# A change to a kernel

A Trainium2 kernel in raw Bass. Each change is traced through the code before it is run; then its result is given, and at the end why.

## The inputs

The reference program's inputs, by name, type and shape:

~~~text
x: float32 [4, 512, 512]
ctx_1024: float32 [4, 512, 256]
g_xattn: float32 [1]
g_ffn: float32 [1]
L0_xattn_Wq: float32 [128, 256]
L0_xattn_bq: float32 [128]
L0_xattn_Wk: float32 [128, 256]
L0_xattn_bk: float32 [128]
L0_ffn_router_w: float32 [8, 512]
L0_ffn_shared_gate: float32 [352, 512]
L0_ffn_shared_up: float32 [352, 512]
L0_ffn_shared_down: float32 [512, 352]
L0_ffn_w_gate: float32 [8, 352, 512]
L0_ffn_w_up: float32 [8, 352, 512]
L0_ffn_w_down: float32 [8, 512, 352]
~~~

## The kernel

This version passes the check below. Parts that the changes do not touch are left out, as marked.

~~~python
from contextlib import ExitStack
import concourse.bass as bass
from concourse import mybir
ALU = mybir.AluOpType
ACT = mybir.ActivationFunctionType
AX = mybir.AxisListType
F32 = mybir.dt.float32
F32R = mybir.dt.float32r
BF16 = mybir.dt.bfloat16
U32 = mybir.dt.uint32
P = 128
EPS = 1e-5
TAKEN = 1e30
TOP = 2
def at_least(eng, sem, n):
    if n > 0:
        eng.wait_ge(sem, n)
def gated_block(nc, x, xT, ctxT, small, wqk, sguT, sdT, wguT, wdT, out):
    NB, L, N = x.shape
    C = ctxT.shape[1]
    D = wqk.shape[3]
    E = wguT.shape[0]
    I = sdT.shape[0]
    LT, NT, CT = L // P, N // P, C // P
    KI = [P, P, I - 2 * P]
    IT = len(KI)
    TT = NB * LT
    TOK = TT * P
    ROW = N // 2 + 2
    DST, WT = N // 2, N // 2 + 1
    GU = 2 * I + E
    REG = P + TOK
    NE = (TOK * TOP + (P - 1) * E) // P
    SLOTS = 4
    NQ = (NE + 2) // SLOTS + 1
    last_b = NB - 1
    HOT = 9
    ORDER = [IT - 1] + list(range(IT - 1))
    Z_BANK = [4, 5, 2, 3]
    DOWN_BANK = [6, 7, 0, 1]
    LAST_K = IT - 1
    xg = nc.dram_tensor("xg", (E * REG + P, ROW), U32, kind="Internal").ap()
    z = nc.dram_tensor("z", (TOP * TOK + NE * P, N), BF16, kind="Internal").ap()
    with ExitStack() as ctx:
        def sb(name, shape, dt=F32):
            return ctx.enter_context(nc.sbuf_tensor(name, shape, dt))
        def sem(name):
            return ctx.enter_context(nc.semaphore(name))
        bank = [ctx.enter_context(nc.psum_tensor(f"bank{i}", [P, 512], F32)) for i in range(8)]
# ... lines 50 to 52 left out
        bq_sb, bk_sb, g_sb = small_sb[:, 0:1], small_sb[:, 1:2], small_sb[:, 2:4]
        tg = sb("tg", [P, 3])
        less_mean = sb("less_mean", [P, 1])
# ... lines 56 to 74 left out
        nmx = sb("nmx", [P, LT])
        den = sb("den", [P, LT])
        rden = sb("rden", [P, LT])
# ... lines 78 to 89 left out
        before = sb("before", [P, E, LT])
# ... lines 91 to 108 left out
        warm = sb("warm", [P, 1])
        acc = sb("acc", [P, TT, N])
        KP = NT // 2
# ... lines 112 to 129 left out
        (cx1,), cx1_end = place((("cx1", [P, CT, L], F32),), hT_end)
# ... lines 131 to 134 left out
        (xT_raw, cx, wqk_sb, q_hi, q_lo, k_hi, k_lo, prob, xT_hi, xT_lo, probT_hi, probT_lo, lnr2), _end = place((
            ("xT_raw", [P, NT, L], F32), ("cx", [P, CT, L], F32), ("wqk_sb", [P, CT, 2, D], F32),
            ("q_hi", [P, L], F32R), ("q_lo", [P, L], F32R), ("k_hi", [P, L], F32R), ("k_lo", [P, L], F32R),
            ("prob", [P, LT, L], F32), ("xT_hi", [P, NT, L], F32R), ("xT_lo", [P, NT, L], F32R),
            ("probT_hi", [P, NT, L], F32R), ("probT_lo", [P, NT, L], F32R), ("lnr2", [P, LT, N], F32)), att)
# ... lines 140 to 166 left out
        def wgu(k, e, lo, n):
            return wgu_lo[:, k, e, lo:lo + n] if k < KP else wgu_hi[:, k - KP, e, lo:lo + n]
        s = {n: sem(n) for n in (
            "ctx_in ctx1_in w_in small_in sgu_in sd_in wgu_in wgu2_in wd_in const gates split_hi split_lo "
            "stat1 var1 rstd1 stat2 var2 rstd2 coef ln2 proj qhi qlo t2 lnThi lnTlo xThi xTlo probT probTlo eng nmax expd rden prb tp "
            "xmm x1 base lgcopy lgT lgshift rexp pick order weight rank place placed scat rowsb rowsb2 sgate sup sigd hid hhi hlo dm shared "
            "sent packed xT_in padrows padout tabs cxt xev cgu csig ch ct cev cy yev dchain pchain hot zsum comb outd").split()}
        s_xl = [sem(f"xt_in{i}") for i in range(SLOTS)]
# ... lines 175 to 177 left out
        X_IN = [sem(f"x_in{b}") for b in range(NB)]
        def sup_at(b, c):
            return {(last_b, 0): IT * last_b, (last_b - 1, 2): IT * last_b + 1}.get((b, c), IT * b + c + 1)
        def gate_bank(b, c):
            if b == last_b:
                return bank[2 if c == 1 else 0]
            return bank[0 if c == 1 else 2]
        def up_bank(b, c):
            return bank[1 if c == 1 or (b == last_b - 1 and c == 2) else 3]
        def down_bank(b, j):
            return bank[DOWN_BANK[j] if b == last_b else 6 + j % 2]
        def lnT(b):
            return (probT_hi, probT_lo) if b == last_b else (lnT_hi, lnT_lo)
        def logit_bank(b):
            return bank[{last_b: 4, last_b - 1: 1}.get(b, 7)]
        def rank_bank(b):
            return bank[{last_b: 5, last_b - 1: 0}.get(b, 6)]
        QK_BANK = 0
        energy_bank = lambda b, j: bank[4 + j] if b == 0 else bank[j % 2 + (6 if b == 1 and j >= 2 else 0)]
        turn_bank = lambda first, j: bank[(2 if first else 4) + j % 2]
        ln2_bank = lambda b, j: bank[(4, 5, 2, 3)[j]] if b == 0 else turn_bank(False, j)
        hot = wgu_lo[:, 0, 0, 0:512]
        CONSTS = 18 + 2 * SLOTS - 1
        block = ctx.enter_context(nc.Block())
        @block.sync
        def _(sp):
            def load_x(b):
                sp.dma_start(acc[:, LT * b:LT * (b + 1), :], x[b].rearrange("(j p) n -> p j n", p=P)).then_inc(X_IN[b], 16)
            def load_ctx(b):
                dst, done = (cx1, "ctx1_in") if b == 1 else (cx, "ctx_in")
                sp.dma_start(dst[:], ctxT[b].rearrange("(k p) l -> p k l", p=P)).then_inc(s[done], 16)
            def load_xT(b):
                sp.dma_start(xT_raw[:], xT[b].rearrange("(k p) l -> p k l", p=P)).then_inc(s["xT_in"], 16)
            load_ctx(0)
            sp.dma_start(wqk_sb[:], wqk).then_inc(s["w_in"], 16)
            load_xT(0)
            load_ctx(1)
            load_x(0)
            sp.dma_start(sgu_raw[:], sguT.rearrange("(k p) i -> p k i", p=P)).then_inc(s["sgu_in"], 16)
            for k in range(IT):
                sp.dma_start(sd_raw[0:KI[k], k, :], sdT[k * P:k * P + KI[k], :]).then_inc(s["sd_in"], 16)
            sp.wait_ge(s["padrows"], 1)
            for e in range(E + 1):
                sp.dma_start(xg[e * REG:e * REG + P, :], padr[:]).then_inc(s["padout"], 16)
            for b in range(1, NB):
                if b > 1:
                    sp.wait_ge(s["proj"], 2 * b)
                    load_ctx(b)
                sp.wait_ge(s["xThi"], b)
                sp.wait_ge(s["xTlo"], b)
                load_xT(b)
                load_x(b)
# ... lines 230 to 247 left out
            def load_za(b):
                sp.dma_start(za[:, LT * b:LT * (b + 1)], zt[0, :, LT * b:LT * (b + 1)]).then_inc(s_za[b], 16)
# ... lines 250 to 275 left out
            nc.gpsimd.tensor_copy(identb[:], ident[:]).then_inc(s["const"], 1)
            def iota(t, pattern, base, mult=0):
                nc.gpsimd.iota(t, pattern, base=base, channel_multiplier=mult,
                               allow_small_or_imprecise_dtypes=True).then_inc(s["const"], 1)
# ... lines 280 to 300 left out
            def gate(c):
                return tg[:, c:c + 1].to_broadcast([P, LT])
# ... lines 303 to 305 left out
                nc.gpsimd.tensor_tensor(rs[0][:], rs[0][:], gate(0), ALU.mult).then_inc(s["rstd1"], 1)
            def factors2(b):
                pool.wait_ge(s["var2"], b + 1)
                nc.gpsimd.tensor_tensor(rs[1][:], ve[1][:], half[:], ALU.pow).then_inc(s["rstd2"], 1)
# ... lines 310 to 315 left out
                nc.gpsimd.tensor_tensor(drop[:], drop[:], mv[1][:, :, 0], ALU.mult).then_inc(s["coef"], 1)
# ... lines 317 to 319 left out
                nc.gpsimd.tensor_tensor(xT_lo[:], xT_raw[:], xT_hi[:].bitcast(F32), ALU.subtract).then_inc(s["xTlo"], 1)
            pool.wait_ge(s["xT_in"], 16)
            nc.gpsimd.tensor_copy(xT_hi[:], xT_raw[:]).then_inc(s["xThi"], 1)
# ... lines 323 to 326 left out
            nc.gpsimd.tensor_tensor(sgu_lo[:], sgu_raw[:], sgu_hi[:].bitcast(F32), ALU.subtract).then_inc(s["split_lo"], 1)
# ... lines 328 to 398 left out
        def _(pe):
            def turn(src, dst):
                for k in range(NT):
                    mm = pe.transpose(dst[:, k * P:(k + 1) * P], src[:, k * P:(k + 1) * P], ident[:])
                return mm
            def three(dst, a_hi, a_lo, b_hi, b_lo, first, last_):
                pe.matmul(dst, a_lo, b_hi, start=first, stop=False)
                pe.matmul(dst, a_hi, b_lo, start=False, stop=False)
                return pe.matmul(dst, a_hi, b_hi, start=False, stop=last_)
            def project(b, n):
                if b == 1:
                    pe.wait_ge(s["ctx1_in"], 16)
                else:
                    pe.wait_ge(s["ctx_in"], 16 * max(b, 1))
                if b == 1:
                    pe.wait_ge(s["qlo"], n + 1)
                elif b:
                    pe.wait_ge(s["hid"], IT * (b - 2) + 2)
                for k in range(CT):
                    mm = pe.matmul(bank[QK_BANK + n][:, :], wqk_sb[:, k, n, :], (cx1 if b == 1 else cx)[:, k, :], start=(k == 0), stop=(k == CT - 1))
                mm.then_inc(s["proj"], 1)
            def energy(b, j):
                if b == 0 or j < 2:
                    pe.wait_ge(s["qlo"], 2 * (b + 1))
                elif b == 1:
                    pe.wait_ge(s["x1"], j + 1)
                else:
                    pe.wait_ge(s["expd"], LT * b + j - 1)
                tok = slice(j * P, (j + 1) * P)
                three(energy_bank(b, j)[:, :], q_hi[:, tok], q_lo[:, tok], k_hi[:], k_lo[:], True, True).then_inc(s["eng"], 1)
            def turn_prob(b, j):
                pe.wait_ge(s["prb"], LT * b + j + 1)
                if j >= 2:
                    pe.wait_ge(s["probTlo"], LT * b + j - 1)
                elif b:
                    pe.wait_ge(s["lnTlo"], LT * (b - 1) + j + 3)
                turn(prob[:, j], turn_bank(b == 0, j)).then_inc(s["tp"], 1)
            def mix(b, rows=range(LT)):
                pe.wait_ge(s["probTlo"], LT * (b + 1))
                pe.wait_ge(s["xTlo"], b + 1)
                for j in rows:
                    if j >= 2:
                        pe.wait_ge(s["x1"], LT * b + j - 1)
                    elif b == last_b:
                        pe.wait_ge(s["shared"], LT * (b - 2) + j + 3)
                    elif b:
                        pe.wait_ge(s["place"], b)
                    for k in range(NT):
                        mm = three(bank[6 + j % 2][:, :], xT_hi[:, k, j * P:(j + 1) * P], xT_lo[:, k, j * P:(j + 1) * P],
                                   probT_hi[:, k, :], probT_lo[:, k, :], k == 0, k == NT - 1)
                    mm.then_inc(s["xmm"], 1)
            def turn_ln2(b, j):
                pe.wait_ge(s["ln2"], LT * b + j + 1)
                if b == 0:
                    pe.wait_ge(s["probTlo"], LT)
                elif j >= 2:
                    pe.wait_ge(s["lnTlo"], LT * b + j - 1)
                else:
                    pe.wait_ge(s["probTlo"], LT * b + j + 3)
                turn(lnr2[:, j], ln2_bank(b, j)).then_inc(s["t2"], 1)
            def turn_logits(b):
                pe.wait_ge(s["lgcopy"], b + 1)
                if b == last_b:
                    pe.wait_ge(s["lnTlo"], TT)
                elif b == last_b - 1:
                    pe.wait_ge(s["expd"], TT)
                elif b:
                    pe.wait_ge(s["shared"], LT * b)
                else:
                    pe.wait_ge(s["expd"], LT * 2)
                for j in range(LT):
                    mm = pe.transpose(logit_bank(b)[:, j * E:(j + 1) * E], lgT[:, j * P:(j + 1) * P], ident[0:E, 0:E])
                mm.then_inc(s["lgT"], 1)
            def rank(b):
                pe.wait_ge(s["pick"], b + 1)
# ... lines 474 to 476 left out
            def wide_shared(b, c, half_, ks=range(NT)):
                row = ORDER[c]
                m = KI[row] + (E if half_ and row == IT - 1 else 0)
                dst = (gate_bank, up_bank)[half_](b, c)
                hi, lo = lnT(b)
                if b == 0 and c == 0:
                    pe.wait_ge(s["split_lo"], 1)
                pe.wait_ge(s["lnTlo"], LT * (b + 1))
                if ks[0] == 0:
                    wide_free(b, c, half_)
                o_ = half_ * I + row * P
                for k in ks:
                    mm = three(dst[0:m, :], sgu_hi[:, k, o_:o_ + m], sgu_lo[:, k, o_:o_ + m],
                               hi[:, k, :], lo[:, k, :], k == 0, k == NT - 1)
                if ks[-1] == NT - 1:
                    mm.then_inc(s[("sgate", "sup")[half_]], 1)
            def wide_free(b, c, half_):
# ... lines 494 to 500 left out
                elif b == last_b - 1 and c == 2:
                    pe.wait_ge(s["hid"], n if half_ else n - 1)
                elif b == last_b - 1 and c == 1:
                    pe.wait_ge(s["place"], b + 1)
                elif c == 0:
                    at_least(pe, s["hid"], IT * b)
                elif c == 1:
                    pe.wait_ge(s["expd"], LT * (b + 2))
                else:
                    pe.wait_ge(s["hid"], IT * b + 1)
            def down(b, j, parts=range(IT)):
                dst = down_bank(b, j)
                if b == 0 and j == 0:
                    pe.wait_ge(s["split_lo"], 1 + IT)
                if parts[0] == 0:
                    if b == last_b:
                        pe.wait_ge(*((s["yev"], NE) if j < 2 else (s["ch"], NE)))
                    elif j >= 2:
                        pe.wait_ge(s["shared"], LT * b + j - 1)
                    else:
                        pe.wait_ge(s["x1"], LT * (b + 1) + j + 3)
                tok = slice(j * P, (j + 1) * P)
                for c in parts:
                    pe.wait_ge(s["hlo"], IT * b + c + 1)
                    k = ORDER[c]
                    m = KI[k]
                    mm = three(dst[:, :], hT_hi[0:m, k, tok], hT_lo[0:m, k, tok],
                               sd_hi[0:m, k, :], sd_lo[0:m, k, :], c == 0, c == IT - 1 and b < last_b)
                if parts[-1] == IT - 1 and b < last_b:
                    mm.then_inc(s["dm"], 1)
            pe.wait_ge(s["hot"], 1)
            for _ in range(HOT):
                pe.matmul(bank[7][:, :], hot[:, 0:P], hot, start=True, stop=True)
            pe.wait_ge(s["w_in"], 16)
            project(0, 0)
            project(0, 1)
            pe.wait_ge(s["qhi"], 2)
            pe.wait_ge(s["qlo"], 1)
            for j in range(2):
                tok = slice(j * P, (j + 1) * P)
                pe.matmul(energy_bank(0, j)[:, :], q_lo[:, tok], k_hi[:], start=True, stop=False)
                pe.matmul(energy_bank(0, j)[:, :], q_hi[:, tok], k_hi[:], start=False, stop=False)
            pe.wait_ge(s["qlo"], 2)
            for j in range(2):
                tok = slice(j * P, (j + 1) * P)
                pe.matmul(energy_bank(0, j)[:, :], q_hi[:, tok], k_lo[:], start=False, stop=True).then_inc(s["eng"], 1)
            energy(0, 2)
            energy(0, 3)
            project(1, 0)
            pe.wait_ge(s["const"], CONSTS)
            for j in range(LT):
                turn_prob(0, j)
            project(1, 1)
            for b in range(last_b - 1):
                mix(b)
                if b == 0:
                    for j in range(LT):
                        energy(1, j)
                    for j in range(LT):
                        turn_ln2(0, j)
                else:
                    project(b + 1, 0)
                    project(b + 1, 1)
                    down(b - 1, 0)
                    turn_ln2(b, 0)
                    turn_ln2(b, 1)
                    down(b - 1, 1)
                    turn_ln2(b, 2)
                    turn_ln2(b, 3)
                    down(b - 1, 2)
                    energy(b + 1, 0)
                    energy(b + 1, 1)
                    down(b - 1, 3)
                    energy(b + 1, 2)
                    energy(b + 1, 3)
                wide_shared(b, 0, 1)
                wide_shared(b, 0, 0, range(0, 2))
                turn_logits(b)
# ... lines 579 to 586 left out
                turn_prob(b + 1, 3)
                wide_shared(b, 2, 1)
            b = last_b - 1
            project(last_b, 0)
            project(last_b, 1)
            mix(b, range(0, 1))
            energy(last_b, 0)
            energy(last_b, 1)
# ... lines 595 to 636 left out
            def experts(q):
                w = pe.value_load(epack_i[0:1, q:q + 1], min_val=0, max_val=E ** (2 * SLOTS - 1) - 1)
                return [(w // E ** i) % E for i in range(2 * SLOTS - 1)]
# ... lines 640 to 721 left out
        def _(act):
            def leave(dst, src, done):
                act.copy(dst, src[:, :].rearrange("p (k l) -> p k l", k=NT)).then_inc(s[done], 1)
            def qk(b):
                at_least(act, s["eng"], LT * b)
                for n, (dst, bias) in enumerate(((q_hi, bq_sb), (k_hi, bk_sb))):
                    act.wait_ge(s["proj"], 2 * b + n + 1)
                    act.activation(dst[:], bank[QK_BANK + n][:, :], ACT.Identity, bias=bias).then_inc(s["qhi"], 1)
            def x_high(b):
                act.wait_ge(s["xT_in"], 16 * (b + 1))
                at_least(act, s["xmm"], LT * b)
                act.copy(xT_hi[:], xT_raw[:]).then_inc(s["xThi"], 1)
            def soft(b, j):
                act.wait_ge(s["nmax"], LT * b + j + 1)
                at_least(act, s["tp"], LT * b)
                act.activation(prob[:, j, :], energy_bank(b, j)[:, :], ACT.Exp, bias=nmx[:, j:j + 1],
                               accum_out=den[:, j:j + 1]).then_inc(s["expd"], 1)
            def normalise(b, j):
                act.wait_ge(s["rden"], LT * b + j + 1)
                act.activation(prob[:, j, :], prob[:, j, :], ACT.Identity, bias=less_mean[:],
                               scale=rden[:, j:j + 1]).then_inc(s["prb"], 1)
            def rows_again(b):
                act.wait_ge(s["ln2"], LT * (b + 1))
                at_least(act, s["scat"], 16 * TOP * LT * b)
                act.copy(lnb_rows[1], lnr2[:]).then_inc(s["rowsb2"], 1)
            def prob_high(b, j):
                at_least(act, s["xmm"], LT * b)
                act.wait_ge(s["tp"], LT * b + j + 1)
                leave(probT_hi[:, :, j * P:(j + 1) * P], turn_bank(b == 0, j), "probT")
            def ln2_high(b, j):
                if b == 0:
                    act.wait_ge(s["split_lo"], 1)
                if b == last_b:
                    act.wait_ge(s["xmm"], TT)
                else:
                    at_least(act, s["sup"], IT * b)
                act.wait_ge(s["t2"], LT * b + j + 1)
                leave(lnT(b)[0][:, :, j * P:(j + 1) * P], ln2_bank(b, j), "lnThi")
            def gate_shared(b, c):
                n = IT * b + c
                m = KI[ORDER[c]]
                act.wait_ge(s["sgate"], n + 1)
                at_least(act, s["hlo"], n - 1)
                act.activation(sig[0:m, n % 2, :], gate_bank(b, c)[0:m, :], ACT.Sigmoid).then_inc(s["sigd"], 1)
            def hidden_high(b, c):
                n = IT * b + c
                m = KI[ORDER[c]]
                act.wait_ge(s["hid"], n + 1)
                at_least(act, s["dm"], LT * b)
                if n == 0:
                    act.wait_ge(s["split_lo"], 1 + IT)
                act.copy(hT_hi[0:m, ORDER[c], :], sig[0:m, n % 2, :]).then_inc(s["hhi"], 1)
            def logits_out(b):
                m = KI[IT - 1]
                act.wait_ge(s["sup"], sup_at(b, 0))
                at_least(act, s["lgT"], b)
                act.copy(lgT[:], up_bank(b, 0)[m:m + E, :]).then_inc(s["lgcopy"], 1)
            def add_ln2(b, j):
                act.wait_ge(s["coef"], b + 1)
                act.wait_ge(s["ln2"], LT * (b + 1))
                t = LT * b + j
                act.activation(acc[:, t, :], acc[:, t, :], ACT.Identity, bias=drop[:, j:j + 1],
                               scale=grow[:, j:j + 1]).then_inc(s["base"], 1)
            act.dma_start(small_sb[:], small).then_inc(s["small_in"], 16)
            act.wait_ge(s["small_in"], 16)
            act.activation(tg[:, 0:2], g_sb, ACT.Tanh).then_inc(s["gates"], 1)
            act.activation(tg[:, 2:3], g_sb[:, 1:2], ACT.Tanh, scale=-1.0).then_inc(s["gates"], 1)
            act.wait_ge(s["const"], CONSTS)
            act.activation(warm[:], less_mean[:], ACT.Exp)
            qk(0)
            soft(0, 0)
            soft(0, 1)
            normalise(0, 0)
            soft(0, 2)
            normalise(0, 1)
            soft(0, 3)
            for j in range(LT):
                prob_high(0, j)
            qk(1)
            act.wait_ge(s["sgu_in"], 16)
            act.copy(sgu_hi[:], sgu_raw[:]).then_inc(s["split_hi"], 1)
            act.wait_ge(s["sd_in"], 16 * IT)
            for k in range(IT):
                act.copy(sd_hi[0:KI[k], k, :], sd_raw[0:KI[k], k, :]).then_inc(s["split_hi"], 1)
            def choice_exp(b):
                act.wait_ge(s["lgshift"], 2 * (b + 1))
                at_least(act, s["weight"], b)
                act.activation(rexp_sb[:], shifted[:], ACT.Exp).then_inc(s["rexp"], 1)
            for b in range(last_b - 1):
                if b:
                    x_high(b + 1)
                    qk(b + 1)
                act.activation(warm[:], less_mean[:], ACT.Exp)
                if b == 0:
                    soft(1, 0)
                for j in range(LT):
                    ln2_high(b, j)
                if b == 0:
                    for j in range(1, LT):
                        soft(1, j)
                    x_high(1)
                rows_again(b)
                if b:
                    for j in range(LT):
                        soft(b + 1, j)
                logits_out(b)
                for j in range(LT):
                    normalise(b + 1, j)
                choice_exp(b)
                gate_shared(b, 0)
                gate_shared(b, 1)
                add_ln2(b, 0)
# ... lines 834 to 842 left out
                prob_high(b + 1, 3)
                hidden_high(b, 2)
            b = last_b - 1
            qk(last_b)
            act.activation(warm[:], less_mean[:], ACT.Exp)
            for j in range(LT):
                soft(last_b, j)
# ... lines 850 to 900 left out
        def _(dve):
            V = nc.vector
# ... lines 903 to 907 left out
            def statistics(rows, n, b, j):
                link(V.bn_stats(out=st[n][:, j, :], in_=rows))
                V.bn_aggr(out=mv[n][:, j, :], in_=st[n][:, j, :]).then_inc(s[f"stat{n + 1}"], 1)
            def variance(n, b):
                dve.wait_ge(s[f"stat{n + 1}"], LT * (b + 1))
                V.tensor_scalar(ve[n][:], mv[n][:, :, 1], EPS, None, ALU.add).then_inc(s[f"var{n + 1}"], 1)
            def ln1_stats(b, j):
                dve.wait_ge(X_IN[b], 16)
                statistics(acc[:, LT * b + j, :], 0, b, j)
            def qk_low(b):
                for n, (dst, hi, bias) in enumerate(((q_lo, q_hi, bq_sb), (k_lo, k_hi, bk_sb))):
                    dve.wait_ge(s["qhi"], 2 * b + n + 1)
                    V.scalar_tensor_tensor(out=dst[:], in0=bank[QK_BANK + n][:, :], scalar=bias, in1=hi[:].bitcast(F32),
                                           op0=ALU.add, op1=ALU.subtract).then_inc(s["qlo"], 1)
            def row_max(b, j):
                dve.wait_ge(s["eng"], LT * b + j + 1)
                V.tensor_reduce(nmx[:, j:j + 1], energy_bank(b, j)[:, :], AX.X, ALU.max, negate=True).then_inc(s["nmax"], 1)
            def over_sum(b, j):
                dve.wait_ge(s["expd"], LT * b + j + 1)
                at_least(dve, s["prb"], LT * b)
                V.reciprocal(rden[:, j:j + 1], den[:, j:j + 1]).then_inc(s["rden"], 1)
            def centred(j):
                dve.wait_ge(s["rden"], j + 1)
                dve.wait_ge(s["prb"], j)
                V.tensor_scalar(prob[:, j, :], prob[:, j, :], rden[:, j:j + 1], -1.0 / N, ALU.mult, ALU.add).then_inc(s["prb"], 1)
            def residual(b, rows=range(LT)):
                dve.wait_ge(s["rstd1"], b + 1)
                early = 0 < b < last_b
                if early and rows[0] == 0:
                    ln1_stats(b + 1, 0)
                for j in rows:
                    t = LT * b + j
                    dve.wait_ge(s["xmm"], t + 1)
                    V.scalar_tensor_tensor(out=acc[:, t, :], in0=bank[6 + j % 2][:, :], scalar=rs[0][:, j:j + 1],
                                           in1=acc[:, t, :], op0=ALU.mult, op1=ALU.add).then_inc(s["x1"], 1)
                    dve.wait_ge(s["x1"], t + 1)
                    statistics(acc[:, t, :], 1, b, j)
                    if early and j + 1 < LT:
                        ln1_stats(b + 1, j + 1)
            def ln2_apply(b):
                variance(1, b)
                if 0 < b < last_b:
                    variance(0, b + 1)
                if b == 0:
                    row_max(1, 0)
                dve.wait_ge(s["rstd2"], b + 1)
                at_least(dve, s["t2"], LT * b)
                at_least(dve, s["rowsb"], b)
                at_least(dve, s["rowsb2"], b)
                for j in range(LT):
                    t = LT * b + j
                    V.tensor_scalar(lnr2[:, j, :], acc[:, t, :], mv[1][:, j, 0:1], rs[1][:, j:j + 1],
                                    ALU.subtract, ALU.mult).then_inc(s["ln2"], 1)
# ... lines 961 to 965 left out
            def prob_low(b, j):
                at_least(dve, s["xmm"], LT * b)
                low(probT_lo, probT_hi, turn_bank(b == 0, j), b, "probT", "probTlo", j)
            def ln2_low(b, j):
                if b < last_b:
                    at_least(dve, s["sup"], IT * b)
                if b == 0:
                    dve.wait_ge(s["split_lo"], 1)
                low(lnT(b)[1], lnT(b)[0], ln2_bank(b, j), b, "lnThi", "lnTlo", j)
            def over_e(v):
                return v.rearrange("p (j a) -> p j a", a=1).to_broadcast([P, v.shape[1], E])
            def choose(b):
                lg = logit_bank(b)[:, 0:LT * E].rearrange("p (j e) -> p j e", e=E)
                dve.wait_ge(s["lgT"], b + 1)
                at_least(dve, s["order"], TOP * b)
                for c in range(TOP):
                    among = lg if c == 0 else ra[1][:]
                    link(V.tensor_reduce(rv[c][:], among, AX.X, ALU.max))
                    link(V.tensor_tensor(ra[2][:], among, over_e(rv[c][:]), ALU.is_equal))
                    link(V.tensor_tensor(ra[2][:], ra[2][:], down_idx[:], ALU.mult))
                    link(V.tensor_reduce(rank_of[:, c, :], ra[2][:], AX.X, ALU.max))
                    link(V.tensor_tensor(mask[c][:], down_idx[:], over_e(rank_of[:, c, :]), ALU.is_equal))
                    if c == 0:
                        link(V.scalar_tensor_tensor(out=ra[1][:], in0=mask[c][:], scalar=-TAKEN, in1=lg,
                                                    op0=ALU.mult, op1=ALU.add))
                V.tensor_tensor(picked[:], mask[0][:], mask[1][:], ALU.add).then_inc(s["pick"], 1)
                V.tensor_tensor(shifted[:, :, 0:E], lg, over_e(rv[0][:]), ALU.subtract).then_inc(s["lgshift"], 1)
                V.tensor_tensor(shifted[:, :, E], rv[1][:], rv[0][:], ALU.subtract).then_inc(s["lgshift"], 1)
                if b:
                    dve.wait_ge(s["scat"], 16 * TOP * LT * b)
                for c in range(TOP):
                    link(V.tensor_tensor(second[:, c, :], rank_of[:, c, :], rank_of[:, 1 - c, :], ALU.is_lt))
                    V.scalar_tensor_tensor(out=lnb[c][:, :, DST], in0=second[:, c, :], scalar=float(TOK),
                                           in1=token[:, LT * b:LT * (b + 1)], op0=ALU.mult, op1=ALU.add).then_inc(s["order"], 1)
            def weights(b):
                dve.wait_ge(s["rexp"], b + 1)
                link(V.tensor_reduce(rv[0][:], rexp_sb[:, :, 0:E], AX.X, ALU.add))
                link(V.reciprocal(cwg[:, 0, :], rv[0][:]))
                V.tensor_tensor(cwg[:, 1, :], cwg[:, 0, :], rexp_sb[:, :, E], ALU.mult).then_inc(s["weight"], 1)
            def places(b):
                dve.wait_ge(s["rank"], b + 1)
                totals = rank_bank(b)[:, LT * E:2 * LT * E].rearrange("p (j e) -> p e j", e=E)
                link(V.tensor_copy(tot[:], totals))
                flat = lambda v: v[:].rearrange("p e j -> p (e j)")
                link(V.tensor_tensor_scan(flat(upto), flat(reset), flat(tot), 0.0, ALU.mult, ALU.add))
                link(V.tensor_tensor(before[:], upto[:], tot[:], ALU.subtract))
                link(V.tensor_tensor(before[:], before[:],
                                     filled[:, 0:E].rearrange("p (e a) -> p e a", a=1).to_broadcast([P, E, LT]), ALU.add))
                link(V.tensor_tensor(filled[:, 0:E], filled[:, 0:E], upto[:, :, LT - 1], ALU.add))
                V.tensor_tensor(ra[0][:], rank_bank(b)[:, 0:LT * E].rearrange("p (j e) -> p j e", e=E),
                                before[:].rearrange("p e j -> p j e"), ALU.add).then_inc(s["place"], 1)
                dve.wait_ge(s["place"], b + 1)
                for c in range(TOP):
                    link(V.tensor_tensor(ra[2][:], mask[c][:], ra[0][:], ALU.mult))
                    link(V.tensor_reduce(rv[c][:], ra[2][:], AX.X, ALU.add))
                at_least(dve, s["scat"], 16 * TOP * LT * b)
                link(V.tensor_copy(slot[:, 0, :], rv[0][:]))
                V.tensor_copy(slot[:, 1, :], rv[1][:]).then_inc(s["placed"], 1)
# ... lines 1024 to 1063 left out
            def shared_hidden(b, c):
                n = IT * b + c
                m = KI[ORDER[c]]
                dve.wait_ge(s["sigd"], n + 1)
                dve.wait_ge(s["sup"], sup_at(b, c))
                V.tensor_tensor(sig[0:m, n % 2, :], sig[0:m, n % 2, :], up_bank(b, c)[0:m, :], ALU.mult).then_inc(s["hid"], 1)
# ... lines 1070 to 1076 left out
            def shared_out(b, j):
                t = LT * b + j
                dve.wait_ge(s["dm"], t + 1)
                dve.wait_ge(s["base"], t + 1)
                V.scalar_tensor_tensor(out=acc[:, t, :], in0=down_bank(b, j)[:, :], scalar=tg[:, 1:2],
                                       in1=acc[:, t, :], op0=ALU.mult, op1=ALU.add).then_inc(s["shared"], 1)
            V.memset(hot, 0.0).then_inc(s["hot"], 1)
            dve.wait_ge(s["small_in"], 16)
            qk_low(0)
            row_max(0, 0)
            row_max(0, 1)
            over_sum(0, 0)
            row_max(0, 2)
            over_sum(0, 1)
            row_max(0, 3)
            over_sum(0, 2)
            centred(2)
            over_sum(0, 3)
            centred(3)
            for j in range(LT):
                prob_low(0, j)
            dve.wait_ge(s["const"], CONSTS)
            dve.wait_ge(s["gates"], 2)
            for j in range(LT):
                ln1_stats(0, j)
            variance(0, 0)
            for b in range(last_b - 1):
                if b == 0:
                    qk_low(1)
                residual(b)
                ln2_apply(b)
                if b:
                    qk_low(b + 1)
                if b == 0:
                    for j in range(LT):
                        ln2_low(0, j)
                    for j in range(1, LT):
                        row_max(1, j)
                else:
                    ln2_low(b, 0)
                    shared_out(b - 1, 0)
                    ln2_low(b, 1)
                    shared_out(b - 1, 1)
                    ln2_low(b, 2)
                    ln2_low(b, 3)
                    shared_out(b - 1, 2)
                    row_max(b + 1, 0)
                    row_max(b + 1, 1)
                    shared_out(b - 1, 3)
                    row_max(b + 1, 2)
                    row_max(b + 1, 3)
                for j in range(LT):
                    over_sum(b + 1, j)
                if b == 0:
                    for j in range(LT):
                        ln1_stats(1, j)
                    variance(0, 1)
                choose(b)
                weights(b)
                places(b)
# ... lines 1137 to 1139 left out
                    prob_low(b + 1, j)
                shared_hidden(b, 2)
            b = last_b - 1
            qk_low(last_b)
            residual(b, range(0, 1))
            row_max(last_b, 0)
            row_max(last_b, 1)
# ... lines 1147 to 1244 left out
def kernel(x, ctx_1024, g_xattn, g_ffn, L0_xattn_Wq, L0_xattn_bq, L0_xattn_Wk, L0_xattn_bk, L0_ffn_router_w,
# ... lines 1246 to 1250 left out
    T = lambda a: np.asarray(a).swapaxes(-1, -2)
# ... lines 1252 to 1262 left out
    args = [nc.dram_tensor(n, a.shape, mb.dt.from_np(a.dtype), kind="ExternalInput").ap() for n, a in arrays.items()]
    shape = np.asarray(x).shape
    o = nc.dram_tensor("out", (shape[0] * shape[1], shape[2]), mb.dt.float32, kind="ExternalOutput").ap()
# ... lines 1266 to 1269 left out
~~~

## The check

Each version is built for the chip and then run in the instruction-level simulator with its race detector on. The run must end, and the outputs must be finite and agree with the reference within bounds. A version can fail by a data race, a semaphore race, a deadlock, NaN or inf, wrong values, a read of memory that it has not written, or a refusal by the build. The simulator fills memory that was never written with NaN and refuses most reads of bytes that still belong to an earlier tile.

## Change 1, to the kernel above

~~~diff
--- before.py
+++ after.py
@@ -34,7 +34,7 @@
     SLOTS = 4
     NQ = (NE + 2) // SLOTS + 1
     last_b = NB - 1
-    HOT = 9
+    HOT = 7
     ORDER = [IT - 1] + list(range(IT - 1))
     Z_BANK = [4, 5, 2, 3]
     DOWN_BANK = [6, 7, 0, 1]
@@ -167,8 +167,8 @@
         def wgu(k, e, lo, n):
             return wgu_lo[:, k, e, lo:lo + n] if k < KP else wgu_hi[:, k - KP, e, lo:lo + n]
         s = {n: sem(n) for n in (
-            "ctx_in ctx1_in w_in small_in sgu_in sd_in wgu_in wgu2_in wd_in const gates split_hi split_lo "
-            "stat1 var1 rstd1 stat2 var2 rstd2 coef ln2 proj qhi qlo t2 lnThi lnTlo xThi xTlo probT probTlo eng nmax expd rden prb tp "
+            "ctx_in ctx0a_in ctx0b_in ctx1_in w_in small_in sgu_in sd_in wgu_in wgu2_in wd_in const gates split_hi split_lo "
+            "stat1 var1 rstd1 stat2 var2 rstd2 coef ln2 proj qhi qlo qhalf t2 lnThi lnTlo xThi xTlo probT probTlo eng nmax expd rden prb tp "
             "xmm x1 base lgcopy lgT lgshift rexp pick order weight rank place placed scat rowsb rowsb2 sgate sup sigd hid hhi hlo dm shared "
             "sent packed xT_in padrows padout tabs cxt xev cgu csig ch ct cev cy yev dchain pchain hot zsum comb outd").split()}
         s_xl = [sem(f"xt_in{i}") for i in range(SLOTS)]
@@ -193,9 +193,13 @@
         def rank_bank(b):
             return bank[{last_b: 5, last_b - 1: 0}.get(b, 6)]
         QK_BANK = 0
-        energy_bank = lambda b, j: bank[4 + j] if b == 0 else bank[j % 2 + (6 if b == 1 and j >= 2 else 0)]
-        turn_bank = lambda first, j: bank[(2 if first else 4) + j % 2]
-        ln2_bank = lambda b, j: bank[(4, 5, 2, 3)[j]] if b == 0 else turn_bank(False, j)
+        def energy_bank(b, j):
+            if b == last_b:
+                return bank[j % 2]
+            return bank[((4, 5, 6, 7), (2, 3, 4, 5), (2, 3, 0, 1))[b][j]]
+        def ln2_bank(b, j):
+            return bank[(6, 7, 2, 3)[j]] if b == 0 else turn_bank(False, j)
+        turn_bank = lambda first, j: bank[2 + j if first else 4 + j % 2]
         hot = wgu_lo[:, 0, 0, 0:512]
         CONSTS = 18 + 2 * SLOTS - 1
         block = ctx.enter_context(nc.Block())
@@ -208,21 +212,24 @@
                 sp.dma_start(dst[:], ctxT[b].rearrange("(k p) l -> p k l", p=P)).then_inc(s[done], 16)
             def load_xT(b):
                 sp.dma_start(xT_raw[:], xT[b].rearrange("(k p) l -> p k l", p=P)).then_inc(s["xT_in"], 16)
-            load_ctx(0)
             sp.dma_start(wqk_sb[:], wqk).then_inc(s["w_in"], 16)
+            for k, done in enumerate(("ctx0a_in", "ctx0b_in")):
+                sp.dma_start(cx[:, k, :], ctxT[0, k * P:(k + 1) * P, :]).then_inc(s[done], 16)
             load_xT(0)
             load_ctx(1)
             load_x(0)
             sp.dma_start(sgu_raw[:], sguT.rearrange("(k p) i -> p k i", p=P)).then_inc(s["sgu_in"], 16)
             for k in range(IT):
                 sp.dma_start(sd_raw[0:KI[k], k, :], sdT[k * P:k * P + KI[k], :]).then_inc(s["sd_in"], 16)
+            sp.wait_ge(s["proj"], 2)
+            load_ctx(2)
             sp.wait_ge(s["padrows"], 1)
             for e in range(E + 1):
                 sp.dma_start(xg[e * REG:e * REG + P, :], padr[:]).then_inc(s["padout"], 16)
             for b in range(1, NB):
-                if b > 1:
-                    sp.wait_ge(s["proj"], 2 * b)
-                    load_ctx(b)
+                if b == 2:
+                    sp.wait_ge(s["proj"], 6)
+                    load_ctx(3)
                 sp.wait_ge(s["xThi"], b)
                 sp.wait_ge(s["xTlo"], b)
                 load_xT(b)
@@ -405,30 +412,39 @@
                 pe.matmul(dst, a_lo, b_hi, start=first, stop=False)
                 pe.matmul(dst, a_hi, b_lo, start=False, stop=False)
                 return pe.matmul(dst, a_hi, b_hi, start=False, stop=last_)
-            def project(b, n):
-                if b == 1:
-                    pe.wait_ge(s["ctx1_in"], 16)
-                else:
-                    pe.wait_ge(s["ctx_in"], 16 * max(b, 1))
-                if b == 1:
-                    pe.wait_ge(s["qlo"], n + 1)
-                elif b:
+            def project(b, n, ks=range(CT)):
+                if ks[0] == 0:
+                    if b == 1:
+                        pe.wait_ge(s["ctx1_in"], 16)
+                        pe.wait_ge(s["qlo"], 2)
+                    else:
+                        pe.wait_ge(s["ctx_in"], 16 * (b - 1))
+                        pe.wait_ge(*((s["qlo"], 4) if b == 2 else (s["expd"], LT * b)))
+                for k in ks:
+                    mm = pe.matmul(bank[QK_BANK + n][:, :], wqk_sb[:, k, n, :], (cx1 if b == 1 else cx)[:, k, :], start=(k == 0), stop=(k == CT - 1))
+                if ks[-1] == CT - 1:
+                    mm.then_inc(s["proj"], 1)
+            def project_first():
+                pe.wait_ge(s["w_in"], 16)
+                for k, done in enumerate(("ctx0a_in", "ctx0b_in")):
+                    pe.wait_ge(s[done], 16)
+                    for n in (1, 0):
+                        mm = pe.matmul(bank[QK_BANK + n][:, :], wqk_sb[:, k, n, :], cx[:, k, :], start=(k == 0), stop=(k == CT - 1))
+                        if k == CT - 1:
+                            mm.then_inc(s["proj"], 1)
+            def energy(b, j):
+                pe.wait_ge(s["qlo"], 2 * (b + 1))
+                if b == 2:
+                    pe.wait_ge(s["hid"], IT * (b - 1))
+                elif b == last_b and j < 2:
                     pe.wait_ge(s["hid"], IT * (b - 2) + 2)
-                for k in range(CT):
-                    mm = pe.matmul(bank[QK_BANK + n][:, :], wqk_sb[:, k, n, :], (cx1 if b == 1 else cx)[:, k, :], start=(k == 0), stop=(k == CT - 1))
-                mm.then_inc(s["proj"], 1)
-            def energy(b, j):
-                if b == 0 or j < 2:
-                    pe.wait_ge(s["qlo"], 2 * (b + 1))
-                elif b == 1:
-                    pe.wait_ge(s["x1"], j + 1)
-                else:
+                elif b == last_b:
                     pe.wait_ge(s["expd"], LT * b + j - 1)
                 tok = slice(j * P, (j + 1) * P)
                 three(energy_bank(b, j)[:, :], q_hi[:, tok], q_lo[:, tok], k_hi[:], k_lo[:], True, True).then_inc(s["eng"], 1)
             def turn_prob(b, j):
                 pe.wait_ge(s["prb"], LT * b + j + 1)
-                if j >= 2:
+                if b and j >= 2:
                     pe.wait_ge(s["probTlo"], LT * b + j - 1)
                 elif b:
                     pe.wait_ge(s["lnTlo"], LT * (b - 1) + j + 3)
@@ -450,7 +466,8 @@
             def turn_ln2(b, j):
                 pe.wait_ge(s["ln2"], LT * b + j + 1)
                 if b == 0:
-                    pe.wait_ge(s["probTlo"], LT)
+                    if j >= 2:
+                        pe.wait_ge(s["expd"], LT + j - 1)
                 elif j >= 2:
                     pe.wait_ge(s["lnTlo"], LT * b + j - 1)
                 else:
@@ -465,7 +482,7 @@
                 elif b:
                     pe.wait_ge(s["shared"], LT * b)
                 else:
-                    pe.wait_ge(s["expd"], LT * 2)
+                    pe.wait_ge(s["x1"], LT)
                 for j in range(LT):
                     mm = pe.transpose(logit_bank(b)[:, j * E:(j + 1) * E], lgT[:, j * P:(j + 1) * P], ident[0:E, 0:E])
                 mm.then_inc(s["lgT"], 1)
@@ -505,7 +522,7 @@
                 elif c == 0:
                     at_least(pe, s["hid"], IT * b)
                 elif c == 1:
-                    pe.wait_ge(s["expd"], LT * (b + 2))
+                    pe.wait_ge(s["qlo"], 2 * (b + 3))
                 else:
                     pe.wait_ge(s["hid"], IT * b + 1)
             def down(b, j, parts=range(IT)):
@@ -531,36 +548,41 @@
             pe.wait_ge(s["hot"], 1)
             for _ in range(HOT):
                 pe.matmul(bank[7][:, :], hot[:, 0:P], hot, start=True, stop=True)
-            pe.wait_ge(s["w_in"], 16)
-            project(0, 0)
-            project(0, 1)
-            pe.wait_ge(s["qhi"], 2)
-            pe.wait_ge(s["qlo"], 1)
+            project_first()
+            pe.wait_ge(s["qhalf"], 1)
             for j in range(2):
                 tok = slice(j * P, (j + 1) * P)
-                pe.matmul(energy_bank(0, j)[:, :], q_lo[:, tok], k_hi[:], start=True, stop=False)
-                pe.matmul(energy_bank(0, j)[:, :], q_hi[:, tok], k_hi[:], start=False, stop=False)
-            pe.wait_ge(s["qlo"], 2)
+                if j == 0:
+                    pe.matmul(energy_bank(0, j)[:, :], q_hi[:, tok], k_hi[:], start=True, stop=False)
+                    pe.wait_ge(s["qlo"], 1)
+                    pe.matmul(energy_bank(0, j)[:, :], q_hi[:, tok], k_lo[:], start=False, stop=False)
+                else:
+                    pe.matmul(energy_bank(0, j)[:, :], q_hi[:, tok], k_hi[:], start=True, stop=False)
+                    pe.matmul(energy_bank(0, j)[:, :], q_hi[:, tok], k_lo[:], start=False, stop=False)
+            pe.wait_ge(s["qhalf"], 2)
             for j in range(2):
                 tok = slice(j * P, (j + 1) * P)
-                pe.matmul(energy_bank(0, j)[:, :], q_hi[:, tok], k_lo[:], start=False, stop=True).then_inc(s["eng"], 1)
+                pe.matmul(energy_bank(0, j)[:, :], q_lo[:, tok], k_hi[:], start=False, stop=True).then_inc(s["eng"], 1)
             energy(0, 2)
             energy(0, 3)
             project(1, 0)
             pe.wait_ge(s["const"], CONSTS)
-            for j in range(LT):
-                turn_prob(0, j)
-            project(1, 1)
+            turn_prob(0, 0)
+            turn_prob(0, 1)
+            project(1, 1, (0,))
+            turn_prob(0, 2)
+            turn_prob(0, 3)
+            project(1, 1, (1,))
             for b in range(last_b - 1):
                 mix(b)
+                for j in range(LT):
+                    energy(b + 1, j)
                 if b == 0:
-                    for j in range(LT):
-                        energy(1, j)
+                    project(2, 0)
                     for j in range(LT):
                         turn_ln2(0, j)
+                    project(2, 1)
                 else:
-                    project(b + 1, 0)
-                    project(b + 1, 1)
                     down(b - 1, 0)
                     turn_ln2(b, 0)
                     turn_ln2(b, 1)
@@ -568,11 +590,9 @@
                     turn_ln2(b, 2)
                     turn_ln2(b, 3)
                     down(b - 1, 2)
-                    energy(b + 1, 0)
-                    energy(b + 1, 1)
                     down(b - 1, 3)
-                    energy(b + 1, 2)
-                    energy(b + 1, 3)
+                    project(b + 2, 0)
+                    project(b + 2, 1)
                 wide_shared(b, 0, 1)
                 wide_shared(b, 0, 0, range(0, 2))
                 turn_logits(b)
@@ -587,8 +607,6 @@
                 turn_prob(b + 1, 3)
                 wide_shared(b, 2, 1)
             b = last_b - 1
-            project(last_b, 0)
-            project(last_b, 1)
             mix(b, range(0, 1))
             energy(last_b, 0)
             energy(last_b, 1)
@@ -734,7 +752,8 @@
             def soft(b, j):
                 act.wait_ge(s["nmax"], LT * b + j + 1)
                 at_least(act, s["tp"], LT * b)
-                act.activation(prob[:, j, :], energy_bank(b, j)[:, :], ACT.Exp, bias=nmx[:, j:j + 1],
+                dst = energy_bank(0, j)[:, :] if b == 0 and j else prob[:, j, :]
+                act.activation(dst, energy_bank(b, j)[:, :], ACT.Exp, bias=nmx[:, j:j + 1],
                                accum_out=den[:, j:j + 1]).then_inc(s["expd"], 1)
             def normalise(b, j):
                 act.wait_ge(s["rden"], LT * b + j + 1)
@@ -788,12 +807,15 @@
             act.activation(tg[:, 2:3], g_sb[:, 1:2], ACT.Tanh, scale=-1.0).then_inc(s["gates"], 1)
             act.wait_ge(s["const"], CONSTS)
             act.activation(warm[:], less_mean[:], ACT.Exp)
-            qk(0)
+            act.wait_ge(s["proj"], 1)
+            act.activation(k_hi[:], bank[QK_BANK + 1][:, :], ACT.Identity, bias=bk_sb).then_inc(s["qhi"], 1)
+            act.wait_ge(s["proj"], 2)
+            act.activation(q_hi[:, 0:L // 2], bank[QK_BANK][:, 0:L // 2], ACT.Identity, bias=bq_sb).then_inc(s["qhalf"], 1)
+            act.activation(q_hi[:, L // 2:], bank[QK_BANK][:, L // 2:], ACT.Identity, bias=bq_sb).then_inc(s["qhi"], 1)
             soft(0, 0)
             soft(0, 1)
             normalise(0, 0)
             soft(0, 2)
-            normalise(0, 1)
             soft(0, 3)
             for j in range(LT):
                 prob_high(0, j)
@@ -808,26 +830,35 @@
                 at_least(act, s["weight"], b)
                 act.activation(rexp_sb[:], shifted[:], ACT.Exp).then_inc(s["rexp"], 1)
             for b in range(last_b - 1):
-                if b:
+                act.activation(warm[:], less_mean[:], ACT.Exp)
+                soft(b + 1, 0)
+                soft(b + 1, 1)
+                ln2_high(b, 0)
+                ln2_high(b, 1)
+                if b == 0:
+                    ln2_high(b, 2)
+                    ln2_high(b, 3)
+                    soft(b + 1, 2)
+                    soft(b + 1, 3)
+                    qk(b + 2)
+                    logits_out(b)
                     x_high(b + 1)
-                    qk(b + 1)
-                act.activation(warm[:], less_mean[:], ACT.Exp)
-                if b == 0:
-                    soft(1, 0)
-                for j in range(LT):
-                    ln2_high(b, j)
-                if b == 0:
-                    for j in range(1, LT):
-                        soft(1, j)
-                    x_high(1)
-                rows_again(b)
-                if b:
                     for j in range(LT):
-                        soft(b + 1, j)
-                logits_out(b)
-                for j in range(LT):
-                    normalise(b + 1, j)
-                choice_exp(b)
+                        normalise(b + 1, j)
+                    choice_exp(b)
+                    rows_again(b)
+                else:
+                    soft(b + 1, 2)
+                    soft(b + 1, 3)
+                    ln2_high(b, 2)
+                    ln2_high(b, 3)
+                    x_high(b + 1)
+                    rows_again(b)
+                    qk(b + 2)
+                    for j in range(LT):
+                        normalise(b + 1, j)
+                    logits_out(b)
+                    choice_exp(b)
                 gate_shared(b, 0)
                 gate_shared(b, 1)
                 add_ln2(b, 0)
@@ -843,7 +874,6 @@
                 prob_high(b + 1, 3)
                 hidden_high(b, 2)
             b = last_b - 1
-            qk(last_b)
             act.activation(warm[:], less_mean[:], ACT.Exp)
             for j in range(LT):
                 soft(last_b, j)
@@ -929,7 +959,7 @@
             def centred(j):
                 dve.wait_ge(s["rden"], j + 1)
                 dve.wait_ge(s["prb"], j)
-                V.tensor_scalar(prob[:, j, :], prob[:, j, :], rden[:, j:j + 1], -1.0 / N, ALU.mult, ALU.add).then_inc(s["prb"], 1)
+                V.tensor_scalar(prob[:, j, :], energy_bank(0, j)[:, :], rden[:, j:j + 1], -1.0 / N, ALU.mult, ALU.add).then_inc(s["prb"], 1)
             def residual(b, rows=range(LT)):
                 dve.wait_ge(s["rstd1"], b + 1)
                 early = 0 < b < last_b
@@ -948,8 +978,9 @@
                 variance(1, b)
                 if 0 < b < last_b:
                     variance(0, b + 1)
-                if b == 0:
-                    row_max(1, 0)
+                if b < last_b - 1:
+                    row_max(b + 1, 0)
+                    row_max(b + 1, 1)
                 dve.wait_ge(s["rstd2"], b + 1)
                 at_least(dve, s["t2"], LT * b)
                 at_least(dve, s["rowsb"], b)
@@ -1082,17 +1113,24 @@
                                        in1=acc[:, t, :], op0=ALU.mult, op1=ALU.add).then_inc(s["shared"], 1)
             V.memset(hot, 0.0).then_inc(s["hot"], 1)
             dve.wait_ge(s["small_in"], 16)
-            qk_low(0)
+            def first_low(dst, src, hi, bias, done):
+                V.scalar_tensor_tensor(out=dst, in0=src, scalar=bias, in1=hi.bitcast(F32),
+                                       op0=ALU.add, op1=ALU.subtract).then_inc(s[done], 1)
+            q_bank, k_bank = bank[QK_BANK], bank[QK_BANK + 1]
+            dve.wait_ge(s["qhi"], 1)
+            first_low(k_lo[:], k_bank[:, :], k_hi[:], bk_sb, "qlo")
+            dve.wait_ge(s["qhalf"], 1)
+            first_low(q_lo[:, 0:L // 2], q_bank[:, 0:L // 2], q_hi[:, 0:L // 2], bq_sb, "qhalf")
+            dve.wait_ge(s["qhi"], 2)
+            first_low(q_lo[:, L // 2:], q_bank[:, L // 2:], q_hi[:, L // 2:], bq_sb, "qlo")
             row_max(0, 0)
             row_max(0, 1)
+            row_max(0, 2)
             over_sum(0, 0)
-            row_max(0, 2)
-            over_sum(0, 1)
             row_max(0, 3)
-            over_sum(0, 2)
-            centred(2)
-            over_sum(0, 3)
-            centred(3)
+            for j in range(1, LT):
+                over_sum(0, j)
+                centred(j)
             for j in range(LT):
                 prob_low(0, j)
             dve.wait_ge(s["const"], CONSTS)
@@ -1105,32 +1143,32 @@
                     qk_low(1)
                 residual(b)
                 ln2_apply(b)
-                if b:
-                    qk_low(b + 1)
+                row_max(b + 1, 2)
                 if b == 0:
                     for j in range(LT):
                         ln2_low(0, j)
-                    for j in range(1, LT):
-                        row_max(1, j)
+                    row_max(1, 3)
+                    for j in range(LT):
+                        over_sum(1, j)
+                    qk_low(2)
+                    for j in range(LT):
+                        ln1_stats(1, j)
+                    variance(0, 1)
                 else:
+                    row_max(b + 1, 3)
                     ln2_low(b, 0)
+                    ln2_low(b, 1)
                     shared_out(b - 1, 0)
-                    ln2_low(b, 1)
+                    over_sum(b + 1, 0)
+                    over_sum(b + 1, 1)
                     shared_out(b - 1, 1)
                     ln2_low(b, 2)
                     ln2_low(b, 3)
+                    over_sum(b + 1, 2)
+                    over_sum(b + 1, 3)
                     shared_out(b - 1, 2)
-                    row_max(b + 1, 0)
-                    row_max(b + 1, 1)
                     shared_out(b - 1, 3)
-                    row_max(b + 1, 2)
-                    row_max(b + 1, 3)
-                for j in range(LT):
-                    over_sum(b + 1, j)
-                if b == 0:
-                    for j in range(LT):
-                        ln1_stats(1, j)
-                    variance(0, 1)
+                    qk_low(b + 2)
                 choose(b)
                 weights(b)
                 places(b)
@@ -1140,7 +1178,6 @@
                     prob_low(b + 1, j)
                 shared_hidden(b, 2)
             b = last_b - 1
-            qk_low(last_b)
             residual(b, range(0, 1))
             row_max(last_b, 0)
             row_max(last_b, 1)
~~~

### Trace

1. Hunks in order.
- `HOT` goes from 9 to 7: warm-up matmuls on bank 7.
- Semaphores `ctx0a_in`, `ctx0b_in` and `qhalf` are added.
- `energy_bank`: b0 4-7, b1 2-5, b2 2,3,0,1, b3 0,1,0,1. `ln2_bank` b0: 6,7,2,3. First `turn_bank`: 2-5.
- sync: `cx` for b0 comes in two halves, `load_ctx(2)` after `proj` 2, `load_ctx(3)` after `proj` 6.
- - PE: new `project`, `project_first`, changed waits in `energy`, `turn_prob`, `turn_ln2`, `turn_logits`, `wide_free`; energy and projections come earlier.
- ACT: `soft(0,j>=1)` writes its energy bank; q is split into halves; `x_high`, `qk` and `rows_again` are reordered.
- DVE: `centred` reads PSUM, `first_low` is added, row maxima, sums and `qk_low` are reordered.

2. Context loads. With four batches, `last_b` is 3. `cx[:, 0]` and `cx[:, 1]` are written by separate DMAs on separate semaphores, and `project_first` waits 16 on each. `load_ctx(2)` overwrites `cx` after `proj` 2, the last matmul over batch 0. `project(2)` waits `ctx_in` 16 and `project(3)` waits 32. `load_ctx(3)` follows `proj` 6, the last read of batch 2. No two `cx` loads are in flight on `ctx_in` at once. Closed.

3. Start. `project_first` runs n=1 before n=0, so `proj` 1 means bank 1 (k) and `proj` 2 means bank 0 (q). ACT reads bank 1 after 1 and bank 0 after 2. The groups interleave in two different banks, so one `start` cannot clear the other's bits.

4. Does `qhalf` race? ACT takes it from 0 to 1. DVE runs `dve.wait_ge(s["qhalf"], 1)` before its own increment, so only ACT can meet value 1 and 2 follows it. `prb` works likewise: `normalise(0,0)` gives 1, and `centred(1..3)` wait 1, 2, 3.

5. Does PE read halves that are written? The first two token tiles cover columns 0:256, the first half of q. `q_hi` there is ready at `qhalf` 1. `k_hi` was issued before it on ACT, whose queue is strict FIFO with pipelined execution; its own signal is `qhi` 1, while PE waits only on the later instruction's completion. That leans on ACT finishing in order, as waits on counts of a single-engine semaphore do. `k_lo` has `qlo` 1, and `q_lo[0:256]` has `qhalf` 2. `energy(0,2)` waits `qlo` 2, behind DVE's wait on `qhi` 2. Each group has one start and one final stop.

6. Bank 0 has two readers. ACT reads `bank[QK_BANK][:, L // 2:]` straight after signalling `qhalf`. DVE, after `qhalf` 1, reads `q_bank[:, 0:L // 2]`. Nothing orders these two reads; DVE waits `qhi` 2 only for the second half. The Trainium skill's PSUM page says ScalarE and VectorE reads of one bank and quadrant collide on hardware, even at disjoint columns. Bytes do not overlap and neither access writes. Whether the check's detector counts two reads as a conflict is not shown. This stays an open risk. The old `qk` had ACT on bank 1 while DVE read bank 0.

7. First softmax. `soft(0,1..3)` reads and writes banks 5,6,7 in fp32, which ACT may do. `row_max(0,j)` precedes through `nmax`. `over_sum(0,j)` waits `expd` j+1, so `centred(j)` reads finished exponentials, one PSUM input. `normalise(0,0)` waits `rden` 1, which follows `row_max(0,2)`, needing only `eng` 3. There is no cycle.

8. Transposes for b0: `turn_prob(0,2)` goes to bank 4 after `prb` 3 and `turn_prob(0,3)` to bank 5 after `prb` 4; the readers of energies 0 and 1 are done. Dropping the `probTlo` wait is sound because four banks are used. `project(1,1,(0,))` leaves bank 1 open across them, a separate zero region. `mix(0)` uses banks 6 and 7 after `probTlo` 4, hence after `centred(2)` and `centred(3)`.

9. Iteration b=0. `energy(1,*)` goes to banks 2-5 after mix has seen `probTlo` 4, which covers every turn reader. `project(2,*)` waits `qlo` 4, the last reads of banks 0/1. `turn_ln2(0,0/1)` uses 6/7 after `ln2`, which follows all `x1`. `turn_ln2(0,2/3)` uses 2/3 after `expd` 5/6. ACT does `soft(1,0)`, `soft(1,1)` before `ln2_high`, and DVE supplies both maxima in `ln2_apply` before `rstd2`. ACT's four `ln2_high` precede `soft(1,3)`, whose maximum follows four `ln2_low`. No cycle.

10. Then `qk(2)` needs `eng` 8 and `proj` 6, both issued by then. `wide_free` for c=1 waits `qlo` 6, covering reads of 0 and 1. `wide_shared(0,0)` uses 2/3 after `lnTlo` 4. `turn_logits(0)` uses bank 7 with `ln2_bank(0,1)` already read, because `wide_shared` waited `lnTlo` 4. `turn_prob(1,0/1)` reuses energy banks 4/5 after `prb` 5/6, issued on ACT behind all the softs and behind `qk(2)`; PE's `qlo` 6 wait also covers them if the unprinted order puts c=1 first.

11. Iteration b=1. `energy(2,*)` waits `qlo` 6 and `hid` 3, so shared banks 0-3 are free. `down(0,0)` waits `x1` 7. `turn_ln2(1,2)` waits `lnTlo` 5, and DVE runs `ln2_low(1,0)` and `(1,1)` before `shared_out`. `down(0,2)` waits `shared` 1. DVE's `ln2_low(1,2)` needs ACT past `soft(2,3)`, whose maxima came earlier. `project(3)` waits `expd` 12, freeing 0/1 of `energy(2,2/3)` and also 2/3 before `wide_shared(1,0)`. `qk(3)` waits `eng` 12, and `c=1` waits `qlo` 8. This drains.

12. Does moving `x_high(2)` behind `ln2_high(1)` deadlock Pool? `x_low` and Pool's loop are left out in part. Old b=0 already had `x_high(1)` behind `ln2_high(0)`, but Pool's b=1 order is not printed; nothing can be concluded. `rows_again(0)` after `choice_exp(0)` is safe: `choose(0)` waits no `scat`.

13. Tail. `ln2_apply(2)` skips early maxima by `b < last_b - 1`. `energy(3,0/1)` waits `qlo` 8 and `hid` 5, replacing the removed projection's `hid` wait; `energy(3,2)` waits `expd` 13. The removed `project`, `qk` and `qk_low` of batch 3 all ran in b=1, and no later `qk` or `qk_low` writes q/k.

14. Weighing. Semaphore counts and bank lifetimes close for all printed paths. The riskiest new access is the in-place exponential in banks 5-7, closed by `dve.wait_ge(s["expd"], LT * b + j + 1)`. What remains open is step 6, two unordered reads of bank 0, which a strict bank-conflict detector would report as a data race. Forecast: a pass, with that race the main alternative.

Verdict before the run: it passes the check (chance of passing: 70 in 100).

### Result

The version failed with a data race.

~~~text
PsumBankConflict: PSUM bank conflict (core 0): DVE READ(bank0) and the earlier Activation READ(bank0) both use PSUM bank 0, partitions 0-31, and nothing orders them: the earlier instruction is Activation instruction #7 and engine DVE is only synchronized with Activation instructions through #6.
Prior Instruction I-5751 : ACT Activation out=[dt.float32r@q_hi_62_set+256:[[512, 128], [1, 256]]] in=[dt.float32@bank0_set+256:[[512, 128], [1, 256]], dt.float32@small_sb_set:[[4, 128], [1, 1]], 1, 0] func=ActivationFunctionType.Identity  update:S[qhi]++1
Current Instruction I-6334 : DVE TensorScalarPtr wait:S[qhalf]>=1 out=[dt.float32r@q_lo_63_set:[[512, 128], [1, 256]]] in=[dt.float32@bank0_set:[[512, 128], [1, 256]], dt.float32@small_sb_set:[[4, 128], [1, 1]], dt.float32@q_hi_62_set:[[512, 128], [1, 256]]] op0=AluOpType.add reverse0=False op1=AluOpType.subtract reverse1=False apply_transpose=False is_tensor_scalar_addr=False is_scalar_tensor_tensor=True is_tensor_tensor_scan=False negate_second_output=False  update:S[qhalf]++1
~~~

## Trying a fix

Step 6 found it: Activation #7 is the `q_hi` second-half read of `bank0` (+256, raising `qhi`); the DVE instruction is the first-half `first_low`, synchronized through #6 by `qhalf` 1. The `qhi` 2 wait must precede both DVE reads; PE's early start remains.

~~~diff
--- before.py
+++ after.py
@@ -1121,6 +1121,6 @@
             first_low(k_lo[:], k_bank[:, :], k_hi[:], bk_sb, "qlo")
             dve.wait_ge(s["qhalf"], 1)
+            dve.wait_ge(s["qhi"], 2)
             first_low(q_lo[:, 0:L // 2], q_bank[:, 0:L // 2], q_hi[:, 0:L // 2], bq_sb, "qhalf")
-            dve.wait_ge(s["qhi"], 2)
             first_low(q_lo[:, L // 2:], q_bank[:, L // 2:], q_hi[:, L // 2:], bq_sb, "qlo")
             row_max(0, 0)
~~~

`qhi` 2 comes from the second ACT read, so both DVE reads of bank 0 follow both ACT reads. ACT waits on nothing from DVE between its two halves, so no cycle arises. Counts are unchanged: `qhalf` still goes 1 by ACT, then 2 by DVE. The main risk is a second fault this one hid, likely in the left-out Pool order around `x_high(2)` or another reordered bank. Chance of passing: 77 in 100.

The patched version passed the check.

The pass confirms that the `qhi` wait ahead of both `first_low` calls for q cures the fault; the patched version was not run on a chip. It gives up only DVE's first-half subtraction running beside ACT's second-half copy, which the bank rule forbids. PE still starts on `qhalf` 1. DVE's own `qhalf` wait is now redundant. The forecast's fear about Pool's left-out order was a guess, and no deadlock appeared.

## Why change 1 failed

The Trainium skill's PSUM page decides: two engines on one bank and quadrant must be ordered, reads and disjoint columns included. Before the change one activation copied all of q, so `qk_low`'s wait on `qhi` covered every ACT read of that bank. A chip would be harmed wherever the reads overlap: the page measured `PSUM_COLLISION`, status 1004, and mostly wrong data. This kernel on a chip was not run.

The trace in hindsight. Step 6 found the exact pair and cited the page, then called it an "open risk" because whether the detector counts two reads "is not shown". The page forbids the overlap whatever the detector counts, so the step should have counted it as a fault. Step 14 repeated the error by ranking a reached fault below a pass. It also named the in-place exponential as the riskiest new access, though a printed semaphore wait orders that access and none orders the pair on bank 0.

Step 5 reaches the right end: PE's wait on `qhalf` 1 counts a later ACT completion than that of `k_hi`, and the message's "synchronized with Activation instructions through #6" fits treating such a wait as covering earlier ACT instructions.

Step 12 left Pool's order open, and the failing run could not settle it, since it stopped at the bank conflict. The patched version keeps the same `x_high` order and ran to the end without a deadlock.

To carry over. When a PSUM evacuation is split so that a second engine may start after the first part, check that the first engine's remaining accesses to that bank are ordered with the second engine's wherever both touch the same 32-partition quadrant; disjoint columns and read-only access do not excuse the pair.
